# A change to a kernel

A Trainium2 kernel in Tile. Each change is traced through the code before it is run; then its result is given, and at the end why.

## The inputs

The reference program's inputs, by name, type and shape:

~~~text
x: float32 [4, 56, 56, 256]
L0_conv_wq: float32 [256, 256]
L0_conv_bq: float32 [256]
L0_conv_wk: float32 [256, 256]
L0_conv_bk: float32 [256]
L0_conv_wv: float32 [256, 256]
L0_conv_bv: float32 [256]
L0_conv_wo: float32 [256, 256]
L0_conv_bo: float32 [256]
L1_conv_global_feat: float32 [8, 256]
L1_conv_pos: float32 [8, 1024, 3]
L1_conv_W_adj: float32 [256, 256]
L1_conv_W_aff: float32 [256, 256]
L1_conv_b_aff: float32 [256]
L1_conv_ln_gamma: float32 [256]
L1_conv_ln_beta: float32 [256]
L2_conv_w_qkv: float32 [256, 768]
L2_conv_b_qkv: float32 [768]
L2_conv_w_proj: float32 [256, 256]
L2_conv_b_proj: float32 [256]
L2_conv_rpb0: float32 [4, 13, 13]
L2_conv_rpb1: float32 [4, 13, 13]
L3_conv_qkv_weight: float32 [768, 256]
L3_conv_qkv_bias: float32 [768]
L3_conv_proj_weight: float32 [256, 256]
L3_conv_proj_bias: float32 [256]
L3_conv_rel_bias_table: float32 [169, 8]
L3_conv_rel_index: int32 [2401]
~~~

## The kernel

This version passes the check below. Parts that the changes do not touch are left out, as marked.

~~~python
from contextlib import ExitStack
import numpy as np
import concourse.bass as bass
import concourse.tile as tile
from concourse import mybir
from concourse._compat import with_exitstack
from concourse.masks import make_identity
FP = mybir.dt.float32
I32 = mybir.dt.int32
AF = mybir.ActivationFunctionType
ALU = mybir.AluOpType
AX = mybir.AxisListType
# ... lines 13 to 15 left out
T = S * S
C = 256
P = 128
CC = C // P
# ... lines 20 to 22 left out
NCH = 7
CH = T // NCH
# ... lines 25 to 52 left out
    at = 0
# ... lines 54 to 68 left out
    out, at = {}, 0
# ... lines 70 to 78 left out
    out, at = {}, 0
# ... lines 80 to 99 left out
    for (a, b), (y0, (x0, x1), (r0, nr), (c0, n), nk, second, at) in types.items():
# ... lines 101 to 141 left out
def fused_blocks(ctx: ExitStack, tc: tile.TileContext, d: dict):
    nc = tc.nc
    out = d["out"]
    const = ctx.enter_context(tc.tile_pool(name="const", bufs=1))
# ... lines 146 to 173 left out
    bv0, bv2, bv3, baff, gamma, beta = (bc[:, i, :] for i in range(6))
# ... lines 175 to 197 left out
    with tc.tile_pool(name="setup", bufs=1) as sp:
        def toeplitz(dst, src, n, rows_q, first, mask):
# ... lines 200 to 205 left out
            for h in range(4):
# ... lines 207 to 211 left out
                step = 512 // n
                for k in range(0, nk, step):
# ... lines 214 to 217 left out
                    mv = mk.rearrange("p (k c) -> p k c", c=n)
                    mv = mv.to_broadcast([QT, kk, n]) if mv.shape[1] == 1 else mv[:, k:k + kk, :]
# ... lines 220 to 258 left out
    def group_stats(pool):
        st = pool.tile([P, CC, NCH, 6], FP, name="gn_st")
        mv = pool.tile([P, CC, 2], FP, name="gn_mv")
# ... lines 262 to 267 left out
        pm = ps_m()
# ... lines 269 to 278 left out
    def normalise(dst, src, gst, h):
        nc.vector.tensor_scalar(dst, src, gst[:, h, 0:1], gst[:, h, 1:2], ALU.subtract, ALU.mult)
    def project(w, col, rhs, n):
        pm = ps_m()
# ... lines 283 to 307 left out
            at = pool.tile([KP, 4 * QT], FP, tag="at", name="at", bufs=3)
# ... lines 309 to 338 left out
    def layer0():
        with tc.tile_pool(name="l0", bufs=1) as big, tc.tile_pool(name="l0w", bufs=2) as pool:
# ... lines 341 to 349 left out
                xn = pool.tile([P, CC, 8, PAD], FP, tag="xn", name="xn0")
# ... lines 351 to 371 left out
                xn = pool.tile([P, CC, 8 * PAD], FP, tag="xn", name="xnq0")
# ... lines 373 to 393 left out
    def layer1():
        with tc.tile_pool(name="l1", bufs=1) as big, tc.tile_pool(name="l1w", bufs=2) as pool:
# ... lines 396 to 398 left out
            for c in range(NCH):
                cols = slice(c * CH, (c + 1) * CH)
                x1 = pool.tile([P, CC, CH], FP, tag="x1", name="x1")
                sq = pool.tile([P, CC, CH], FP, tag="sq", name="sq", bufs=1)
# ... lines 403 to 421 left out
            for t in range(NT):
# ... lines 423 to 447 left out
                    at = pool.tile([QT, 4 * QT], FP, tag="at", name="at1", bufs=3)
# ... lines 449 to 465 left out
                mv = pool.tile([QT, 2], FP, tag="mv", name="mv1")
# ... lines 467 to 469 left out
                rstd = pool.tile([QT, 1], FP, tag="rstd", name="rstd")
# ... lines 471 to 482 left out
    def layer2():
        with tc.tile_pool(name="l2", bufs=1) as big, tc.tile_pool(name="l2w", bufs=2) as pool:
# ... lines 485 to 494 left out
            for c in range(NCH):
                n = min(10, S - 8 * c)
                xn = pool.tile([P, CC, 10 * S], FP, tag="xn", name="xn2")
                for h in range(CC):
                    normalise(xn[:, h, :n * S], xT[:, h, 8 * c * S:(8 * c + n) * S], gst, h)
# ... lines 500 to 506 left out
                for t0 in range(0, len(tiles), 4):
                    pm = ps_m()
                    sizes = []
                    for j, (slot, r, nr) in enumerate(tiles[t0:t0 + 4]):
# ... lines 511 to 513 left out
                        sizes.append(nr * S)
# ... lines 515 to 522 left out
                for slot, r0, nr in sets:
                    xp = pool.tile([P, CC, 2, 2, 4 * G2], FP, tag="xp", name="xp2", bufs=1)
                    for h in range(CC):
                        for a in range(2):
                            src = xT[:, h, r0 * S:(r0 + 2 * nr) * S].rearrange("p (i a j b) -> p a b i j", a=2, b=2, j=G2)
                            normalise(xp[:, h, a, :, :nr * G2].rearrange("p b (i j) -> p b i j", j=G2), src[:, a], gst, h)
# ... lines 529 to 537 left out
            for g in range(NCH):
                xn = pool.tile([P, CC, 10 * S], FP, tag="xn", name="xnq2")
# ... lines 540 to 542 left out
                for h in range(CC):
                    normalise(xn[:, h, :CH], xT[:, h, g * CH:(g + 1) * CH], gst, h)
# ... lines 545 to 549 left out
                for i in range(4):
# ... lines 551 to 554 left out
                    elif t >= NT - 2:
# ... lines 556 to 561 left out
                    a, b = divmod(i, 2)
# ... lines 563 to 565 left out
                    elif g == NCH - 1:
# ... lines 567 to 573 left out
                    for head in range(0, 4, 2):
                        mk = m1 if nr1 == 8 else m1e[:, :, e1:e1 + 7, :]
                        attend(pool, 8 * S, head, (
# ... lines 577 to 579 left out
                            [(u * QT, n, lambda h, slot=slot, n=n: v1[:n, slot, h * HD:(h + 1) * HD])
                             for u, (slot, n) in enumerate(vt1)],
                        ), po, sums)
                    for head in range(4, 8, 2):
                        attend(pool, 8 * S, head, (
# ... lines 585 to 587 left out
                            [(u * QT, n, lambda h, slot=slot, n=n: v2[:n, a, b, slot, (h - 4) * HD:(h - 3) * HD])
                             for u, (slot, n) in enumerate(vt2)],
# ... lines 590 to 598 left out
    def layer3(store_rows):
        with tc.tile_pool(name="l3", bufs=1) as big, tc.tile_pool(name="l3w", bufs=2) as pool:
            gst = group_stats(big)
            for wr in range(8):
# ... lines 603 to 610 left out
                xn = pool.tile([P, CC, WC], FP, tag="xn", name="xn3")
                for h in range(CC):
                    for w, x in pieces(xn[:, h, :].rearrange("p (w i j) -> p w i j", i=7, j=7), h):
                        normalise(w, x, gst, h)
# ... lines 615 to 635 left out
                for head in range(0, NH, 2):
# ... lines 637 to 652 left out
                    nc.gpsimd.tensor_tensor(lg, lg, mx.to_broadcast([98, 2, 4, 98]), ALU.subtract)
# ... lines 654 to 660 left out
                        at = pool.tile([98, WC], FP, tag="at", name="at3", bufs=3)
# ... lines 662 to 676 left out
                for _, n, r0 in rows:
                    store_rows(r0, n)
    for b in range(NIMG):
# ... lines 680 to 685 left out
        layer1()
# ... lines 687 to 689 left out
def direct_blocks(ctx: ExitStack, tc: tile.TileContext, d: dict, watch):
    nc = tc.nc
    const = ctx.enter_context(tc.tile_pool(name="dconst", bufs=1))
    dram = ctx.enter_context(tc.tile_pool(name="ddram", bufs=1, space=bass.MemoryType.DRAM))
    ps = None
    no_step = lambda: None
    stream_of = [[d["x"][b] for b in range(NIMG)]]
    stream_of += [[dram.tile([C, T], FP, name=f"x{l}_{b}") for b in range(NIMG)] for l in range(1, 4)]
# ... lines 698 to 706 left out
    bv0, bv2, bv3, baff, gamma, beta = (bc[:, i, :] for i in range(6))
# ... lines 708 to 717 left out
    def psum_tile(tag, bufs, banks=1):
        shape = [P, 512] if banks == 1 else [P, banks, 512]
        return ps.tile(shape, FP, tag=tag, name="ps_" + tag, bufs=bufs)
# ... lines 721 to 727 left out
    parts_of = [NCH, NB0, NCH, 2 * NSB]
    raw = [[const.tile([P, CC, n, 6], FP, name=f"st{l}_{b}") for b in range(NIMG)] for l, n in enumerate(parts_of)]
    stats, pending = {}, []
    seen_parts = {}
    def add_stats(l, b, i, x):
        if l < 4:
# ... lines 734 to 736 left out
            if seen_parts[l, b] == parts_of[l]:
                pending.extend(group_stats(l, b))
    def group_stats(l, b):
        st = raw[l][b]
        mv = const.tile([P, CC, 2], FP, name=f"mv{l}_{b}")
        gst = const.tile([P, CC, 2], FP, name=f"gst{l}_{b}")
        dv = const.tile([P, CC], FP, name=f"dv{l}_{b}")
        def channels():
            for h in range(CC):
                nc.vector.bn_aggr(out=mv[:, h, :], in_=st[:, h].rearrange("p a b -> p (a b)"))
        def mean():
            pm = ps_m()
            nc.tensor.matmul(pm[:, :CC], lhsT=group, rhs=mv[:, :, 0], start=True, stop=True)
            nc.vector.tensor_copy(gst[:, :, 0], pm[:, :CC])
            nc.vector.tensor_tensor(dv, mv[:, :, 0], gst[:, :, 0], ALU.subtract)
            nc.vector.tensor_tensor(dv, dv, dv, ALU.mult)
            nc.vector.tensor_tensor(dv, dv, mv[:, :, 1], ALU.add)
# ... lines 754 to 762 left out
    def step_stats():
        if pending:
            pending.pop(0)()
    def known(l, b):
        while (l, b) not in stats:
            pending.pop(0)()
        return stats[l, b]
    def normalise(dst, src, gst, h):
        nc.vector.tensor_scalar(dst, src, gst[:, h, 0:1], gst[:, h, 1:2], ALU.subtract, ALU.mult)
    def project(w, col, rhs, n):
        pm = ps_m()
# ... lines 774 to 783 left out
        pm = ps_m()
# ... lines 785 to 793 left out
    def value_tiles(v, a, c, n, xn, w, bias, dst):
        t0, t1 = c * n // P, (c + 1) * n // P if (c + 1) * n < T else -(-T // P)
        pm = ps_m()
        sizes = [min(P, T - t * P) for t in range(t0, t1)]
        mine = sizes[2 * a:2 * a + 2]
        for j, k in enumerate(mine):
# ... lines 800 to 803 left out
        for k in sorted(set(mine)):
            js = [j for j, kj in enumerate(mine) if kj == k]
# ... lines 806 to 819 left out
    def attend_quads(pool, units):
        def logits(w):
# ... lines 822 to 824 left out
            for u, (k, q, *_) in enumerate(w["pieces"]):
# ... lines 826 to 833 left out
            nc.gpsimd.tensor_tensor(ev[1], ev[1], w["emask"].to_broadcast([nk, 2, nu * nq]), ALU.mult)
        def products(w):
            nk, nq = w["nk"], w["nq"]
            for k in range(2):
                for u, (_, _, v, start, stop) in enumerate(w["pieces"]):
# ... lines 839 to 843 left out
        held, done = None, no_step
        for w in units:
            logits(w)
            done()
            w["fill"]()
            if held:
                products(held)
                done = held["done"]
            held = w
        done()
        products(held)
        held["done"]()
    def attend_pairs(pool, units):
        def logits(w):
# ... lines 858 to 861 left out
            for i, (k, q, _) in enumerate(w["quads"]):
# ... lines 863 to 866 left out
            for a in range(2):
# ... lines 868 to 873 left out
                else:
                    nc.scalar.activation(ev, sv, AF.Exp)
                    nc.gpsimd.tensor_tensor(parts(ev), parts(ev), w["emask"], ALU.mult)
                w["e"].append(e)
# ... lines 878 to 884 left out
        def products(w):
            nk, nq = w["nk"], w["nq"]
            for k in range(2):
                for i, (_, _, v) in enumerate(w["quads"]):
# ... lines 889 to 895 left out
        held = None
        for w in units:
            logits(w)
            if held:
                both(held)
            w["fill"]()
            if held:
                products(held)
                held["done"]()
            held = w
        both(held)
        products(held)
        held["done"]()
    def spread(units, steps):
        n = len(units)
        for i, w in enumerate(units):
            mine = steps[i * len(steps) // n:(i + 1) * len(steps) // n]
            w["fill"] = lambda mine=mine: [f() for f in mine]
            yield w
    def lazily(make, i, n):
        made = []
        return [lambda k=k: (made or made.extend(make(i)), made[k]()) for k in range(n)]
    hr = lambda j: slice(j * HD, (j + 1) * HD)
    def layer0(early, big, pool, brief):
        types, width = tile_types()
        xs, looks = {}, {}
        def load(r, held=xs, tag="x"):
            b, g = divmod(r, NCH)
            held[r] = brief.tile([P, CC, CH], FP, tag=tag, name="x0", bufs=3 if tag == "x" else 4)
            nc.sync.dma_start(out=held[r], in_=tokens_of(0, b, g * CH, CH))
        def first_look(r):
            add_stats(0, *divmod(r, NCH), looks.pop(r))
        q = {(0, i): brief.tile([P, CC, BT], FP, tag="q", name="q0", bufs=6) for i in range(3)}
        for r in (3, 4, 5, 6, 0, 1, 2):
            load(r, *(() if r < 3 else (looks, "xs")))
# ... lines 931 to 934 left out
        known(0, 0)
# ... lines 936 to 947 left out
        def prepare(r):
            c = r % NCH
            xn = xns[r] = brief.tile([P, CC, CH + P // 2], FP, tag="xn", name="xn0")
            x = xs.pop(r)
            at = left(c, CH)
            for h in range(CC):
                normalise(xn[:, h, at:at + CH], x[:, h, :], known(0, r // NCH), h)
# ... lines 955 to 958 left out
            if 3 < r + 2 < NIMG * NCH:
                load(r + 2)
        def project_rows(r):
            b, g = divmod(r, NCH)
            xn = xns.pop(r)
            at = left(g, CH)
            v = brief.tile([P, 4, C], FP, tag="v", name="v0", bufs=1)
            def values(a):
                value_tiles(v, a, g, CH, xn, wv, bv0, vd[b])
# ... lines 968 to 974 left out
            def queries(m):
                pm = project(wq, m * P, lambda h: xn[:, h, at:at + CH], CH)
                y = 8 * g
                while y < 8 * (g + 1):
# ... lines 979 to 985 left out
            return [lambda f=f, m=m: f(m) for f in (values, keys, queries) for m in range(2)]
        def pair(r, t):
            b, g = divmod(r, NB0)
            ty = (tile_type(g, NB0), tile_type(t, NTC))
            (r0, _), (x0, x1) = key_range(TR * g, TR * (g + 1)), COLS[t:t + 2]
            _, _, (_, nr), _, nk, second, at = types[ty]
            c0, n = key_range(x0, x1)
            nq = TR * (x1 - x0)
            kk = (kE if t in (0, NTC - 1) else kI)[:, :, t // 2].rearrange("p q r c -> p q (r c)")
            qq = q[b, g].rearrange("p q (r c) -> p q r c", c=S)[:, :, :, x0:x1]
            box = {}
            def gather():
                box["o"] = psum_tile("o", 2)
                box["v"] = pool.tile([P, 2, C], FP, tag="vp", name="vp0", bufs=3)
                src = vd[b][:, :]
                for u, k0 in enumerate((0, second)):
                    for p, y, x, rows, cols in row_runs(k0, nk, n):
                        nc.sync.dma_start(out=box["v"][p:p + rows * cols, u, :], in_=bass.AP(
                            src.tensor, src.offset + ((r0 + y) * S + c0 + x) * C, [[S * C, rows], [C, cols], [1, C]]))
            def finish():
                pv = box["o"][:, :4 * nq].rearrange("p (q k c) -> p q k c", q=CC, c=nq)
                rs = pool.tile([P, CC * QT], FP, tag="rs", name="rs0")[:, :CC * nq]
                rv = rs.rearrange("p (q c) -> p q c", q=CC)
                if ty == (1, 1):
                    nc.vector.reciprocal(rv, pv[:, :, 1, :])
                else:
                    nc.vector.tensor_tensor(
                        rv, pv[:, :, 1, :],
                        outside[:, 3 * ty[0] + ty[1]:3 * ty[0] + ty[1] + 1, :nq].to_broadcast([P, CC, nq]), ALU.add)
                    nc.vector.reciprocal(rv, rv)
                seen_by_row(pool, rs, NTC * r + t)
                nc.vector.tensor_tensor(
                    attns[r].rearrange("p q (r c) -> p q r c", c=S)[:, :, :, x0:x1],
                    pv[:, :, 0, :].rearrange("p q (r c) -> p q r c", c=x1 - x0),
                    rs.rearrange("p (q r c) -> p q r c", q=CC, c=x1 - x0), ALU.mult)
            def quad(hq):
# ... lines 1022 to 1024 left out
                return (keys, lambda j: qq[hr(j), hq],
                        lambda j, u: box["v"][:nk, u, (4 * hq + j) * HD:(4 * hq + j + 1) * HD])
            m = [m0t[:nk, a:a + 1, at:at + 2 * nq].rearrange("p (o i) c -> p o i c", o=1).to_broadcast([nk, 2, 2, 2 * nq])
                 for a in range(2)]
            return dict(quads=[quad(0), quad(1)], nk=nk, nq=nq, mask=m[0], emask=m[1], first=gather, done=finish,
                        o=lambda k, i: box["o"][:, (2 * i + k) * nq:(2 * i + k + 1) * nq])
        def project_out(r):
            b, g = divmod(r, NB0)
            x = pool.tile([P, CC, BT], FP, tag="xr", name="xr0")
            nc.sync.dma_start(out=x, in_=tokens_of(0, b, g * BT, BT))
            def step(m):
                pm = project(wo, m * P, lambda h: attns[r][:, h, :], BT)
                nc.vector.scalar_tensor_tensor(x[:, m, :], pm, bo0[:, m:m + 1], x[:, m, :], ALU.add, ALU.add)
                if m:
                    add_stats(1, b, g, x)
                    nc.sync.dma_start(out=tokens_of(1, b, g * BT, BT), in_=x)
            return [lambda m=m: step(m) for m in range(CC)]
        def stream():
            n = NIMG * NCH
            rows = []
            for c in range(2, n):
                rows += lazily(project_rows, c, 6)
                rows.append(lambda c=c: prepare(c + 1) if c + 1 < n else None)
            look_at = {}
            for b in range(NIMG - 1):
                for i in range(NCH):
                    look_at.setdefault(NB0 * b + min(i // 2 + (b == 0), 3), []).append((b + 1) * NCH + i)
            gone = 0
            for r in range(NIMG * NB0):
                b, g = divmod(r, NB0)
                to = min(len(rows), (7 * (7 * r + 12)) // 8)
                steps, gone = rows[gone:to], to
                steps += [lambda i=i: first_look(i) for i in sorted(looks)]
                steps.append(lambda r=r: [load(i, looks, "xs") for i in look_at.get(r + 1, [])])
                for i in range(3 if g > 3 or g == 0 else 0):
                    steps.insert(2 * i, step_stats)
                if r:
                    steps += table[:3]
                    if len(table) in (1, 2, 3):
                        steps.append(tables.close)
                    del table[:3]
                    at = (len(steps) + 1) // 2
                    steps[at:at] = project_out(r - 1)
                attns[r] = pool.tile([P, CC, BT], FP, tag="attn", name="attn0")
                yield from spread([pair(r, t) for t in range(NTC)], steps)
        for r in range(3):
            prepare(r)
            if r == 0:
                load(3)
            if r < 2:
                for step in project_rows(r):
                    step()
# ... lines 1077 to 1081 left out
        for step in project_out(NIMG * NB0 - 1):
            step()
    def layer1(early, big, pool, late, next_layer):
        NB, REST = divmod(T, P)
        NC4 = NB // 4
        nonlocal m_bufs
        m_bufs = 1
        w_aff = weight(early, "waff", C)
        acc = big.tile([P, NB, C + 1], FP, name="acc")
        racc = big.tile([P, C + 1], FP, name="racc")
        xnT = big.tile([P, CC, (NB + 1) * P], FP, name="xnT")
        xw = big.tile([P, NB + 1, C + 1], FP, name="xw")
        xdr = big.tile([P, CC, P], FP, name="xdr")
        offd = big.tile([P, P], FP, name="offd")
        nc.vector.tensor_scalar(offd, ident, -1.0, 1.0, ALU.mult, ALU.add)
        nc.vector.memset(xw[:, :, C:], -1.0)
        def tokens(b, c, ps_a=ps_m):
            tiles = range(4 * c, min(4 * c + 4, NB + 1))
            k, m = P, len(tiles)
# ... lines 1101 to 1119 stand in the diff
                    for h in range(CC):
                        nc.tensor.matmul(pm[:k, i:i + 1], lhsT=sq[:, h, i * P:i * P + k], rhs=ones[:, 0:1],
                                         start=(h == 0), stop=(h == CC - 1))
                nc.vector.tensor_scalar_max(rn[:k, :m, 0], pm[:k, :m], TINY * TINY)
                nc.gpsimd.tensor_tensor(rn[:k, :m, 0], rn[:k, :m, 0], mhalf[:k, 0:1].to_broadcast([k, m]), ALU.pow)
                nc.gpsimd.tensor_tensor(
                    dg[:k, :m, :k], ident[:k, :k].rearrange("p (o q) -> p o q", o=1).to_broadcast([k, m, k]),
                    rn[:k, :m, :].to_broadcast([k, m, k]), ALU.mult)
            def values(i0):
                pm = ps_a()
                mm = min(2, m - i0)
                for i in range(i0, i0 + mm):
                    for h in range(CC):
                        nc.tensor.matmul(pm[:k, (i - i0) * C:(i - i0 + 1) * C], lhsT=box["x"][:, h, i * P:i * P + k],
                                         rhs=w_aff[:, h, :], start=(h == 0), stop=(h == CC - 1))
                evac(i0 // 2, xw[:k, 4 * c + i0:4 * c + i0 + mm, :C],
                     pm[:k, :mm * C].rearrange("p (a b) -> p a b", b=C))
            def unit_length():
                pm = ps_a()
                nc.tensor.matmul(pm[:, :n].rearrange("p (m k) -> p m k", k=k), lhsT=ones[:k, :], rhs=box["dg"][:k, :m, :k],
                                 start=True, stop=True)
                nc.vector.tensor_tensor(xnT[:, :, 4 * c * P:4 * c * P + n], box["x"][:, :, :n],
                                        pm[:, :n].rearrange("p (o k) -> p o k", o=1).to_broadcast([P, CC, n]), ALU.mult)
# ... lines 1143 to 1149 stand in the diff
            xd[j] = pool.tile([P, CC, P], FP, tag="xd", name="xd", bufs=3)
            for h in range(CC):
                nc.gpsimd.tensor_scalar_mul(xd[j][:, h, :], xnT[:, h, j * P:(j + 1) * P], adj[:, h:h + 1])
        def logits(b, j, first, last):
            n = (last - first) * P
            s = psum_tile("s", 2)
            for h in range(CC):
                nc.tensor.matmul(s[:, :n], lhsT=xd[j][:, h, :], rhs=xnT[:, h, first * P:last * P],
                                 start=(h == 0), stop=(h == CC - 1))
            e = pool.tile([P, 512], FP, tag="e", name="e1", bufs=3)
            nc.scalar.activation(e[:, :n], s[:, :n], AF.Exp, scale=5.0)
            if first == j:
# ... lines 1162 to 1167 stand in the diff
            else:
                touched.add((b, i))
                copy(acc[:, i, :], pv[:, :C + 1])
        def rest_logits(q):
            s = psum_tile("s", 2)
# ... lines 1173 to 1181 left out
            for h in range(CC):
                nc.tensor.matmul(s[:REST, :REST], lhsT=xdr[:, h, :REST], rhs=xnT[:, h, NB * P:NB * P + REST],
                                 start=(h == 0), stop=(h == CC - 1))
            own = pool.tile([REST, REST], FP, tag="own", name="own", bufs=1)
            nc.scalar.activation(own, s[:REST, :REST], AF.Exp, scale=5.0)
            nc.gpsimd.tensor_tensor(own, own, offd[:REST, :REST], ALU.mult)
            return e, own
        def rest_transposed(e):
            at = pool.tile([P, 512], FP, tag="at", name="at1")
# ... lines 1191 to 1195 left out
        def rest_products(b, q, e, own, at):
            po = psum_tile("o", 2)
            for i in range(4):
                pv = [psum_tile("v", 2) for a in range(2)]
                for a in range(2):
                    half = slice(a * REST, (a + 1) * REST)
                    nc.tensor.matmul(pv[a][:, :C + 1], lhsT=e[half, i * P:(i + 1) * P], rhs=xw[half, NB, :], start=True, stop=True)
                for a in range(2):
                    add_up(b, 8 * q + 4 * a + i, pv[a], (nc.vector.tensor_copy, nc.scalar.copy)[a])
# ... lines 1205 to 1210 stand in the diff
                nc.vector.tensor_copy(racc, po[:, :C + 1])
            else:
                nc.vector.tensor_tensor(racc, racc, po[:, :C + 1], ALU.add)
        def transposed(b, j, first, last, e):
            at = pool.tile([P, 512], FP, tag="at", name="at1")
# ... lines 1216 to 1224 left out
        def products(b, j, first, last, e, at):
# ... lines 1226 to 1229 left out
            def by_row(i):
                nc.tensor.matmul(out[j][:, :C + 1], lhsT=e[:, col(i)] if i == j else at[:, col(i)],
                                 rhs=xw[:, i, :], start=(i == j), stop=(i == NB - 1))
# ... lines 1233 to 1236 left out
            rows = list(range(first, last))
            if first == j:
                by_row(rows.pop(0))
            for n, i in enumerate(others):
# ... lines 1241 to 1246 stand in the diff
        def residual(b, c):
            if (b, c) not in xr and c < NCH:
                xr[b, c] = late.tile([P, CC, CH], FP, tag="xr", name="xr1", bufs=3)
                nc.sync.dma_start(out=xr[b, c], in_=tokens_of(1, b, c * CH, CH))
            return xr.get((b, c))
        def finish(b, j):
            n = P if j < NB else REST
            y = late.tile([P, C + 1], FP, tag="y", name="y", bufs=5) if j < NB else y_rest
            u = pool.tile([P, C], FP, tag="u", name="u")
            rd = pool.tile([P, 1], FP, tag="rd", name="rd")
            nc.gpsimd.tensor_tensor(u[:n], xw[:n, j, :C], baff[:n], ALU.add)
            if j < NB:
                nc.vector.tensor_tensor(y, out[j][:, :C + 1], acc[:, j, :], ALU.add)
            else:
                nc.vector.tensor_copy(y[:n], racc[n:])
                nc.vector.tensor_tensor(y[:n], y[:n], racc[:n], ALU.add)
            nc.vector.reciprocal(rd[:n], y[:n, C:])
            y = y[:n, :C]
            nc.vector.scalar_tensor_tensor(y, y, rd[:n], u[:n], ALU.mult, ALU.add)
            st = pool.tile([P, 6], FP, tag="st", name="st1")
            mv = pool.tile([P, 2], FP, tag="mv", name="mv1")
            nc.vector.bn_stats(out=st[:n], in_=y)
            nc.vector.bn_aggr(out=mv[:n], in_=st[:n])
# ... lines 1270 to 1279 stand in the diff
                    nc.tensor.transpose(pt[:, h * n:(h + 1) * n], y[:, h * P:(h + 1) * P], ident[:n, :n])
                pt = pt[:, :CC * n].rearrange("p (h q) -> p h q", h=CC)
                t0 = j * P
                while t0 < j * P + n:
                    c = t0 // CH
                    t1 = min(j * P + n, (c + 1) * CH)
                    x = residual(b, c)
                    xv = x[:, :, t0 - c * CH:t1 - c * CH]
                    nc.vector.tensor_tensor(xv, xv, pt[:, :, t0 - j * P:t1 - j * P], ALU.add)
                    full[b, c] = full.get((b, c), 0) + t1 - t0
                    if full[b, c] == CH:
# ... lines 1291 to 1296 stand in the diff
            if b == 0:
                units += [(b, None, q) for q in range(2)]
            for j in range(NB):
                units += [(b, j, i, min(i + 4, NB)) for i in range(j, NB, 4)]
                if j == 0:
                    units.append((b, None, 2))
                if b + 1 < NIMG and 0 <= j - 20 < 2:
                    units.append((b + 1, None, j - 20))
# ... lines 1305 to 1324 stand in the diff
        def replace(b, c):
# ... lines 1326 to 1333 stand in the diff
                for c in (NC4, 2 * w[2], 2 * w[2] + 1):
                    now((w[0], c))
                return rest_logits(w[2])
            now((w[0], (w[3] - 1) // 4))
            return logits(*w)
        e = begin(units[0])
        for k, w in enumerate(units):
            b, j, first = w[:3]
            if first == j:
# ... lines 1343 to 1346 left out
                if (b, j) == (NIMG - 2, 8):
                    small += [(done + 20, step, None) for step in next_layer()]
# ... lines 1349 to 1354 left out
            if j is None:
                rest_products(b, first, *e, at)
                done += 4
                if first == NC4 // 2 - 1:
                    last_add = finish(b, NB)
            else:
# ... lines 1361 to 1369 stand in the diff
        xs = held["xs"] = {}
        def load(i):
            b, c = divmod(i, 2 * NSB)
            xs[i] = early.tile([P, CC, WC2], FP, tag="x", name="x2")
            nc.sync.dma_start(out=xs[i], in_=tokens_of(2, b, c * WC2, WC2))
        held["load"] = load
        load(0)
        held["w"] = weight(early, "wqkv2", 3 * C)
        bias = held["bias"] = early.tile([P, 4, w1 + w2], FP, name="bias2", bufs=1)
        for a in (1, 0):
            nc.sync.dma_start(out=bias[:, 2 * a:2 * a + 2, :], in_=d["bias2"][:, 2 * a:2 * a + 2, :])
        def exponential(h, i):
            part = bias[:, h, i * (w1 + w2) // 3:(i + 1) * (w1 + w2) // 3]
            nc.scalar.activation(part, part, AF.Exp)
        return [lambda h=h, i=i: exponential(h, i) for h in (2, 3) for i in range(3)]
    def layer2(held, big, pool, brief, last_steps):
        nonlocal m_bufs
        m_bufs = 2
        xs, load, w_qkv, bias = (held[n] for n in ("xs", "load", "w", "bias"))
# ... lines 1389 to 1396 left out
        def prepare(i):
            b, c = divmod(i, 2 * NSB)
            x = xs.pop(i)
            if i + 1 < NIMG * 2 * NSB:
                load(i + 1)
            xn = xns[i] = brief.tile([P, CC, 448], FP, tag="xn", name="xn2")
            at = left(c, WC2)
            for h in range(CC):
                normalise(xn[:, h, at:at + WC2], x[:, h, :], known(2, b), h)
# ... lines 1406 to 1409 left out
        def project_rows(i):
            b, c = divmod(i, 2 * NSB)
            xn = xns.pop(i)
# ... lines 1413 to 1417 left out
            def values(a):
                value_tiles(v, a, c, WC2, xn, w_qkv[:, :, 2 * C:], bv2, vd[b])
# ... lines 1420 to 1439 left out
            return [lambda f=f, m=m: f(m) for f in (values, keys, queries) for m in range(2)]
        def pair(r, m, i):
            im, g = divmod(r, NSB)
            box = {}
# ... lines 1444 to 1451 left out
            else:
                n, y, at0 = G2, g, w1
                a, b = divmod(i, 2)
# ... lines 1455 to 1457 left out
            _, ways, (_, nr), nc_, nk, second, at = (types2 if m else types1)[tile_type(y, n // TR), 0 if m else i % 2]
# ... lines 1459 to 1463 left out
            def gather():
                box["o"] = psum_tile("o", 2)
                box["v"] = pool.tile([P, 2, 2, P], FP, tag="vp", name="vp2", bufs=3)
                src = vd[im][:, :]
                for t in range(2):
# ... lines 1469 to 1473 left out
                    for u, k0 in enumerate((0, second)):
                        for p, ky, kx, rows, some in row_runs(k0, nk, nc_):
                            nc.sync.dma_start(out=box["v"][p:p + rows * some, t, u, :], in_=bass.AP(
                                src.tensor, src.offset + v0 + ky * sr + kx * sc, [[sr, rows], [sc, some], [1, P]]))
            def finish():
                pv = box["o"][:, :4 * nq].rearrange("p (t k c) -> p t k c", t=2, c=nq)
                rs = pool.tile([P, 2 * QT], FP, tag="rs", name="rs2")[:, :2 * nq]
                nc.vector.reciprocal(rs.rearrange("p (t c) -> p t c", t=2), pv[:, :, 1, :])
                seen_by_row(pool, rs, NIMG * NB0 * NTC + 8 * r + 4 * m + i)
                dst = view(attns[r])
                if cols[0][1] == cols[1][0]:
                    nc.vector.tensor_tensor(
                        dst[:, :, cols[0][0]:cols[1][1]].rearrange("p r (t c) -> p t r c", t=2),
                        pv[:, :, 0, :].rearrange("p t (r c) -> p t r c", c=nw),
                        rs.rearrange("p (t r c) -> p t r c", t=2, c=nw), ALU.mult)
                else:
                    for t, (x0, x1) in enumerate(cols):
                        nc.vector.tensor_tensor(dst[:, :, x0:x1], pv[:, t, 0, :].rearrange("p (r c) -> p r c", c=nw),
                                                rs[:, t * nq:(t + 1) * nq].rearrange("p (r c) -> p r c", c=nw), ALU.mult)
            def quad(t):
# ... lines 1494 to 1496 left out
                return keys, lambda j: qq[hr(j), :, cols[t][0]:cols[t][1]], lambda j, u: box["v"][:nk, t, u, hr(j)]
# ... lines 1498 to 1500 left out
            return dict(quads=[quad(0), quad(1)], nk=nk, nq=nq, mask=both(0), emask=both(2), first=gather, done=finish,
                        o=lambda k, t: box["o"][:, (2 * t + k) * nq:(2 * t + k + 1) * nq])
        def project_out(r):
            b, g = divmod(r, NSB)
            def step(y, m, box={}):
                c = 2 * g + y
                if m == 0:
                    box["x"] = pool.tile([P, CC, WC2], FP, tag="xr", name="xr2")
                    nc.sync.dma_start(out=box["x"], in_=tokens_of(2, b, c * WC2, WC2))
                x = box["x"]
                pm = project(w_p, m * P, lambda h: attns[r][:, h, y * WC2:(y + 1) * WC2], WC2)
                nc.vector.scalar_tensor_tensor(x[:, m, :], pm, bp2[:, m:m + 1], x[:, m, :], ALU.add, ALU.add)
                if m:
                    add_stats(3, b, c, x)
                    nc.sync.dma_start(out=tokens_of(3, b, c * WC2, WC2), in_=x)
            return [lambda m=m, y=y: step(y, m) for y in range(2) for m in range(CC)]
        def stream():
            n = NIMG * NSB
            for r in range(n):
                attns[r] = pool.tile([P, CC, 2 * WC2], FP, tag="attn", name="attn2")
                work = [[] for _ in range(8)]
                for y, i in enumerate((2 * r + 3, 2 * r + 4)):
                    if i < 2 * n:
                        v0, v1, k0, k1, q0, q1 = lazily(project_rows, i, 6)
                        for a, steps in enumerate(((v0, k0), (v1, q0), (k1,), (q1,))):
                            work[4 * y + a] += steps
                    if i + 1 < 2 * n:
                        work[4 * y + 3].append(lambda i=i: prepare(i + 1))
                if r:
                    for u, step in zip((2, 3, 6, 7), project_out(r - 1)):
                        work[u].append(step)
                for u in (1, 4, 5):
                    work[u].append(step_stats)
                for u, w in enumerate(pair(r, m, i) for i in range(4) for m in range(2)):
                    w["fill"] = lambda steps=work[u]: [f() for f in steps]
                    yield w
        prepare(0)
        for i in range(3):
            prepare(i + 1)
            for step in project_rows(i):
                step()
                if i and last_steps:
                    last_steps.pop(0)()
        for step in last_steps:
            step()
        attend_pairs(pool, stream())
        for step in project_out(NIMG * NSB - 1):
            step()
    m3d = dram.tile([98, 2, NH, 4, 98], FP, name="m3d")
    def table_steps(big, pool):
# ... lines 1551 to 1580 left out
        def mask(ty):
# ... lines 1582 to 1585 left out
            mv = m.rearrange("p (q j) k -> p q j k", j=4)[:, :, 2:4]
            nc.scalar.activation(mv, mv, AF.Exp)
# ... lines 1588 to 1590 left out
    def check_sizes(pool):
        pos = pool.tile([P, d["pos"].shape[1]], FP, name="pos")
        nc.sync.dma_start(out=pos, in_=d["pos"])
        nc.vector.tensor_tensor(pos, pos, pos, ALU.mult)
        nc.vector.tensor_scalar(pos, pos, POS_MAX ** 2, 2 * SUM_MAX, ALU.is_gt, ALU.mult)
        nc.vector.tensor_reduce(watch[1][:, 2 * CC:2 * CC + 1], pos, AX.X, ALU.add)
        nc.vector.tensor_tensor(pos[:, :CC], adj, adj, ALU.mult)
        nc.vector.tensor_scalar(pos[:, :CC], pos[:, :CC], ADJ_MAX ** 2, 2 * SUM_MAX, ALU.is_gt, ALU.mult)
        nc.vector.tensor_reduce(watch[1][:, 2 * CC + 1:], pos[:, :CC], AX.X, ALU.add)
    def layer3(early, big, pool, brief):
        def image_rows(wr):
            return [(0, 7, 7 * wr + 3)] if wr < 7 else [(0, 4, S - 4), (4, 3, 0)]
        def transfer(l, r, x, out):
            b, wr = divmod(r, 8)
# ... lines 1605 to 1608 left out
        def load(r):
            xs[r] = early.tile([P, CC, WC], FP, tag="x", name="x3")
            transfer(3, r, xs[r], 0)
        load(0)
        w_qkv = weight(early, "wqkv3", 3 * C)
# ... lines 1614 to 1622 left out
        def prepare(r):
            x = xs.pop(r)
            if r + 1 < NIMG * 8:
                load(r + 1)
            xn = xns[r] = early.tile([P, CC, WC], FP, tag="xn", name="xn3")
            for h in range(CC):
                for w, xv in parts(xn[:, h, :], x[:, h, :]):
                    normalise(w, xv, known(3, r // 8), h)
        def project_rows(r):
            xn = xns.pop(r)
# ... lines 1633 to 1642 left out
            def values(a):
                value_rows(v, a, 98, xn, w_qkv[:, :, 2 * C:], bv3)
            return [lambda f=f, m=m: f(m) for m in range(2) for f in (keys, queries, values)]
        def quad(r, hq):
            b, wr = divmod(r, 8)
            qT, kT, v = qkv[r]
            box = {}
            def output(k, u):
                if k + u == 0:
                    box["o"] = psum_tile("o", 1, 2)
                return box["o"][:, k, u * 98:(u + 1) * 98]
            def finish():
                rs = pool.tile([P, WC], FP, tag="rs", name="rs3")
                nc.vector.reciprocal(rs, box["o"][:, 1, :WC])
                seen(rs)
                nc.vector.scalar_tensor_tensor(attns[r][:, hq, :], box["o"][:, 0, :WC], 1.0, rs, ALU.mult, ALU.mult,
                                               accum_out=watch[2][:, 2 * r + hq:2 * r + hq + 1])
# ... lines 1660 to 1665 left out
            return dict(pieces=[piece(u) for u in range(4)], nk=98, nq=98, width=WC, mask=mk[:, 0:2, :],
                        emask=mk[:, 2:4, :], sum=watch[2][:98, i:i + 1], o=output, first=no_step, done=finish)
        def project_out(r):
            x = pool.tile([P, CC, WC], FP, tag="xr", name="xr3")
            transfer(3, r, x, 0)
            def step(m):
                pm = project(w_p, m * P, lambda h: attns[r][:, h, :], WC)
                pr = pool.tile([P, WC], FP, tag="pr", name="pr3")
                nc.scalar.activation(pr, pm, AF.Identity, bias=bp3[:, m:m + 1])
                for w, xv in parts(pr, x[:, m, :]):
                    nc.gpsimd.tensor_tensor(xv, xv, w, ALU.add)
                if m:
                    transfer(4, r, x, 1)
            return [lambda m=m: step(m) for m in range(CC)]
        def stream():
            n = NIMG * 8
            for r in range(n):
# ... lines 1683 to 1685 left out
                for hq in range(CC):
                    steps = out[hq:hq + 1] + rows[3 * hq:3 * hq + 3]
                    if hq and r + 2 < n:
                        steps.append(lambda r=r: prepare(r + 2))
                    steps.append(step_stats)
                    w = quad(r, hq)
                    w["fill"] = lambda steps=steps: [f() for f in steps]
# ... lines 1693 to 1695 left out
        for step in project_rows(0):
            step()
        attend_quads(pool, stream())
        for r in range(NIMG * 8 - 2, NIMG * 8):
            for step in project_out(r):
                step()
    E = mybir.EngineType
    def run(l, layer, fixed, kinds):
        nonlocal ps
        with ExitStack() as pools:
            own = [pools.enter_context(pool_of(l, k)) for k in kinds]
            ps = pools.enter_context(tc.tile_pool(name=f"dpsum{l}", bufs=2, space=PSUM, reuse_waits="tile"))
            if fixed:
                pools.enter_context(tc.manual_schedule(engines=fixed))
            return layer(own)
    def pool_of(l, k):
        return tc.tile_pool(name=f"d{l}" + ("e", "", "w", "l")[k], bufs=(2, 1, 2, 2)[k],
                            side="right" if l % 2 else "left", reuse_waits="tile")
    run(0, lambda own: layer0(*own), None, range(4))
# ... lines 1715 to 1721 stand in the diff
    nc = tc.nc
    n = len(watch)
    t = pool.tile([P, n + 2], FP, name="bounds")
    for i, w in enumerate(watch):
        nc.vector.tensor_reduce(t[:, i:i + 1], w, AX.X, ALU.add)
    nc.vector.tensor_tensor(t[:, :n], t[:, :n], t[:, :n], ALU.mult)
# ... lines 1728 to 1734 left out
def _bias2(rpb, n):
    types, width = window_types(n)
    m = np.full((P, 4, width), NEG, np.float32)
    for y1, tiles, (r0, _), nc_, nk, second, at in types.values():
        for x1, x2 in tiles:
            qr, qc = np.divmod(np.arange(TR * (x2 - x1)), x2 - x1)
            y, x, c0 = y1 + qr, x1 + qc, window_range(x1, x2, n)[0]
            y0, x0 = np.clip(y - 3, 0, n - 7), np.clip(x - 3, 0, n - 7)
            for u, k0 in enumerate((0, second)):
                kr, kc = np.divmod(k0 + np.arange(nk), nc_)
                ky, kx = (r0 + kr)[:, None], (c0 + kc)[:, None]
                ok = (ky >= y0) & (ky <= y0 + 6) & (kx >= x0) & (kx <= x0 + 6)
# ... lines 1747 to 1751 left out
def _arrays(i):
# ... lines 1753 to 1763 left out
    b2, b3 = np.asarray(i["L2_conv_b_qkv"]), np.asarray(i["L3_conv_qkv_bias"])
    g["vec"] = f(np.stack([col(v) for v in (
        i["L0_conv_bk"], i["L0_conv_bo"], b2[C:2 * C], i["L2_conv_b_proj"], b3[C:2 * C], i["L3_conv_proj_bias"],
        np.diagonal(np.asarray(i["L1_conv_W_adj"])), i["L0_conv_bq"], b2[:C], b3[:C])], axis=1))
    g["bc"] = f(np.stack([np.asarray(v) for v in (
        i["L0_conv_bv"], b2[2 * C:], b3[2 * C:], i["L1_conv_b_aff"], i["L1_conv_ln_gamma"], i["L1_conv_ln_beta"])]))
# ... lines 1770 to 1804 left out
~~~

## The check

Each version is built for the chip and then run in the instruction-level simulator with its race detector on. The run must end, and the outputs must be finite and agree with the reference within bounds. A version can fail by a data race, a semaphore race, a deadlock, NaN or inf, wrong values, a read of memory that it has not written, or a refusal by the build. The simulator fills memory that was never written with NaN and refuses most reads of bytes that still belong to an earlier tile. Tile gives a tile its slot at its first write; tiles of one tag take their slots in the order in which the code first writes them, while other ready work may be reordered; a deadlock over slots is found when the kernel is built.

## Change 1, to the kernel above

~~~diff
--- before.py
+++ after.py
@@ -1101,19 +1101,19 @@
             n = m * P
             box = {}
             def load():
-                x = early.tile([P, CC, 512], FP, tag="x", name="x1")
+                x = box["x0"] = early.tile([P, CC, 512], FP, tag="x", name="x1")
                 if c < NC4:
                     nc.sync.dma_start(out=x[:, :, :n], in_=tokens_of(1, b, 4 * c * P, n))
                 else:
                     for i in range(2):
                         nc.sync.dma_start(out=x[:, :, i * REST:(i + 1) * REST], in_=tokens_of(1, b, NB * P, REST))
-                x1 = box["x"] = early.tile([P, CC, 512], FP, tag="xn", name="xn1")
-                sq = box["sq"] = x
-                for h in range(CC):
-                    normalise(x1[:, h, :n], x[:, h, :n], known(1, b), h)
-                nc.scalar.activation(sq[:, :, :n], x1[:, :, :n], AF.Square)
+                box["x"] = early.tile([P, CC, 512], FP, tag="xn", name="xn1")
+            def normal(h):
+                normalise(box["x"][:, h, :n], box["x0"][:, h, :n], known(1, b), h)
+                if h:
+                    nc.scalar.activation(box["x0"][:, :, :n], box["x"][:, :, :n], AF.Square)
             def lengths():
-                pm, sq = ps_a(), box["sq"]
+                pm, sq = ps_a(), box["x0"]
                 rn = early.tile([P, 4, 1], FP, tag="rn", name="rn")
                 dg = box["dg"] = early.tile([P, 4, P], FP, tag="dg", name="dg", bufs=1)
                 for i, t in enumerate(tiles):
@@ -1143,7 +1143,7 @@
                 if c == NC4:
                     for h in range(CC):
                         nc.gpsimd.tensor_scalar_mul(xdr[:, h, :], xnT[:, h, NB * P:], adj[:, h:h + 1])
-            return [load, lengths] + [lambda i=i: values(i) for i in range(0, m, 2)] + [unit_length]
+            return [load], [lambda h=h: normal(h) for h in range(CC)], [lengths] + [lambda i=i: values(i) for i in range(0, m, 2)] + [unit_length]
         xd, out, xr = {}, {}, {}
         y_rest = late.tile([REST, C + 1], FP, name="yr", bufs=1)
         def scaled(j):
@@ -1162,6 +1162,15 @@
                 nc.gpsimd.tensor_tensor(e[:, :P], e[:, :P], offd, ALU.mult)
             return e
         touched = set()
+        ticks, due = [], []
+        ticked = 0
+        def tick():
+            nonlocal ticked
+            ticked += 1
+            if due and due[0][0] <= ticked:
+                due.pop(0)[1]()
+            elif ticks:
+                ticks.pop(0)()
         def add_up(b, i, pv, copy=nc.vector.tensor_copy):
             if (b, i) in touched:
                 nc.vector.tensor_tensor(acc[:, i, :], acc[:, i, :], pv[:, :C + 1], ALU.add)
@@ -1205,6 +1214,7 @@
                 for a in range(2):
                     nc.tensor.matmul(po[a * REST:(a + 1) * REST, :C + 1], lhsT=at[:, i * P + a * REST:i * P + (a + 1) * REST],
                                      rhs=xw[:, 8 * q + 4 * a + i, :], start=(i == 0), stop=(i == 3 and (a == 1 or own is None)))
+                tick()
             if own is not None:
                 nc.tensor.matmul(po[:REST, :C + 1], lhsT=own, rhs=xw[:REST, NB, :], start=False, stop=True)
             if q == 0:
@@ -1241,6 +1251,7 @@
                 by_column(i)
                 if n:
                     by_row(rows.pop(0))
+                tick()
             for i in rows:
                 by_row(i)
         full = {}
@@ -1270,10 +1281,16 @@
             nc.vector.tensor_scalar_add(mv[:n, 1:2], mv[:n, 1:2], LN_EPS)
             rstd = pool.tile([P, 1], FP, tag="rstd", name="rstd")
             nc.gpsimd.tensor_tensor(rstd[:n], mv[:n, 1:2], mhalf[:n, 0:1], ALU.pow)
-            nc.vector.tensor_scalar(y, y, mv[:n, 0:1], rstd[:n], ALU.subtract, ALU.mult)
-            nc.gpsimd.tensor_tensor(y, y, gamma[:n], ALU.mult)
-            nc.gpsimd.tensor_tensor(y, y, beta[:n], ALU.add)
-            nc.vector.scalar_tensor_tensor(y, y, 0.01, y, ALU.mult, ALU.max)
+            def normal():
+                nc.vector.tensor_scalar(y, y, mv[:n, 0:1], rstd[:n], ALU.subtract, ALU.mult)
+                nc.gpsimd.tensor_tensor(y, y, gamma[:n], ALU.mult)
+                nc.gpsimd.tensor_tensor(y, y, beta[:n], ALU.add)
+            def leaky():
+                nc.vector.scalar_tensor_tensor(y, y, 0.01, y, ALU.mult, ALU.max)
+                if j < NB:
+                    small.append((done + 3, add, None))
+                    if j == NB - 1:
+                        small.append((done + 3, last_add, None))
             def add():
                 pt = ps_m()
                 for h in range(CC):
@@ -1291,6 +1308,8 @@
                         add_stats(2, b, c, x)
                         nc.sync.dma_start(out=tokens_of(2, b, c * CH, CH), in_=x)
                     t0 = t1
+            due.extend([(ticked + 2, normal), (ticked + 5, leaky)])
+            due.sort(key=lambda a: a[0])
             return add
         units = []
         for b in range(NIMG):
@@ -1305,20 +1324,29 @@
         turn = iter(range(6 * (NC4 + 1)))
         fresh = [tokens(0, c, lambda: psum_tile(*(("v", 2), ("o", 2), ("t", 1), ("s", 2))[next(turn) % 4])) for c in range(NC4 + 1)]
         for c in range(2):
-            fresh[c].pop(0)()
+            fresh[c][0].pop()()
         for c in range(NC4 + 1):
-            for step in fresh[c]:
+            for step in fresh[c][1] + fresh[c][2]:
                 step()
             if c + 2 <= NC4:
-                fresh[c + 2].pop(0)()
+                fresh[c + 2][0].pop()()
         small, done = [], 0
+        normals = {}
+        def ready(chunk):
+            for step in normals.pop(chunk, []):
+                if step in ticks:
+                    ticks.remove(step)
+                    step()
         def small_step():
-            for i, (when, step, _) in enumerate(small):
+            for i, (when, step, chunk) in enumerate(small):
                 if when <= done:
                     small.pop(i)
+                    if chunk:
+                        ready(chunk)
                     return step()
             step_stats()
         def now(chunk):
+            ready(chunk)
             for item in [a for a in small if a[2] == chunk]:
                 small.remove(item)
                 item[1]()
@@ -1326,8 +1354,9 @@
             if b < NIMG:
                 for item in [a[2] for a in small if a[2]]:
                     now(item)
-                load, *steps = tokens(b, c)
+                (load,), normals[b, c], steps = tokens(b, c)
                 load()
+                ticks.extend([no_step] * 4 + normals[b, c])
                 small[:0] = [(done + 8, step, (b, c)) for step in steps]
         def begin(w):
             if w[1] is None:
@@ -1361,9 +1390,10 @@
                 products(*w, e, at)
                 done += w[3] - first
                 if w[3] == NB:
-                    adds = [finish(b, j)] + ([last_add] if j == NB - 1 else [])
-                    small += [(done + 6, add, None) for add in adds]
+                    finish(b, j)
             e = ahead
+        while ticks or due:
+            tick()
         return [step for _, step, _ in small]
     (types1, w1), (types2, w2) = window_types(S), window_types(G2)
     def layer2_ahead(early, held):
@@ -1715,7 +1745,7 @@
     with pool_of(2, 0) as early, ExitStack() as ends:
         late = ends.enter_context(pool_of(1, 3))
         held = {}
-        last_steps = run(1, lambda own: layer1(*own, late, lambda: layer2_ahead(early, held)), {E.PE}, range(3))
+        last_steps = run(1, lambda own: layer1(*own, late, lambda: layer2_ahead(early, held)), {E.PE, E.DVE}, range(3))
         run(2, lambda own: layer2(held, *own, last_steps), None, range(1, 4))
     run(3, lambda own: layer3(*own), {E.PE, E.DVE, E.Activation, E.Pool}, range(4))
 def unsafe(tc, pool, watch, flag):
~~~

### Trace

1. Hunks in order.
 - `tokens`: `load` now only issues the DMA and creates the `xn` tile. The two `normalise` calls and the Square move to `normal(h)`. `lengths` reads `box["x0"]`. The return value becomes three lists.
 - New `ticks`, `due`, `ticked` and `tick()`.
 - `tick()` is called once per `i` in `rest_products` and once per `others` entry in `products`.
 - `finish`: its tail becomes `normal` and `leaky`, queued in `due` at `ticked + 2` and `ticked + 5`. Tags `mv` and `rstd` therefore live longer.
 - Prologue: indexes the three lists.
 - `normals`, `ready`, `small_step`, `now`, `replace`: run the delayed normalisation before its chunk's steps.
 - Main loop: `finish(b, j)` alone, adds queued from `leaky`, then `while ticks or due: tick()`.
 - `run(1, ...)`: fixed engines become `{E.PE, E.DVE}`.

2. Prologue. NC4: `CH = T // NCH` and `cols` of `8*S` give T = 7·8·S = S², so S = 56, T = 3136, CH = 448. Then `NB, REST = divmod(3136, 128)` gives 24 and 64, and NC4 = 6. `fresh[0][0].pop()()` and `fresh[1][0].pop()()` load chunks 0 and 1 into the two `x` slots. For c = 0, `fresh[0][1] + fresh[0][2]` runs both normals, then lengths, values and unit_length; `fresh[2]` loads afterwards. The last use of chunk 0's `x` and `xn` tiles is then already emitted, so slot order follows code order. The last trip, c = 6, loads nothing. Closed.

3. Are `box["x"]` and `box["x0"]` written before `lengths` and `unit_length` read them in the main loop? `(load,), normals[b, c], steps = tokens(b, c)` unpacks a one-element list, and `load()` runs at once, setting both entries. The Square runs when `h` is 1, after both halves of `xn` are normalised. A step leaves `small` either through `small_step`, with `if chunk: ready(chunk)`, or through `now`, which calls `ready(chunk)` first. `ready` runs whatever remains in `ticks` and removes it. The four `no_step` entries only delay. A chunk (b, c) is a non-empty tuple, so the truth test is right. Closed by `ready(chunk)`.

4. Names in the closures. `leaky` reads `small`, `done` and `last_add`, all variables of `layer1`; `small` and `done` are assigned before the first `finish`, and `last_add`, read only when `j == NB - 1`, is set when `first == NC4 // 2 - 1`, that is q = 2, just after j = 0. `y` in the closures is the rebound `y[:n, :C]`. `j` is an argument of `finish`, so each closure keeps its own. Closed.

5. Operands. `tensor_scalar` still takes `mv[:n, 0:1]` and `rstd[:n]` as fp32 scalars from SBUF; nothing new touches PSUM from Pool. Each instruction is the same as before, only placed elsewhere. No legality issue arises.

6. How many `mv` tiles can be alive? `mv = pool.tile([P, 2], FP, tag="mv", name="mv1")` carries no `bufs`. `pool` is kind 2 in `range(3)`, and `bufs=(2, 1, 2, 2)[k]` gives 2 slots. Formerly the last reader, the `tensor_scalar`, was emitted inside the same `finish`. Now it sits in `normal`, emitted at a later `tick`. So a third `finish` before the first one's `normal` would need a third slot. The question is whether three finishes can fall within too few ticks.

7. Ticks per column. `products` ticks once per entry of `others`. The definition of `others` is left out, but `by_row(rows.pop(0))` handles `first == j` on its own and `by_column` is the mirrored half, so it holds the blocks of the unit other than j: 23 − j ticks per column in all. First trip: j = 0 has 23 ticks, so any `normal` queued before it is out long before that column's `finish`. Middle, j = 12: 11 ticks, fine. Late columns: j = 19 has 4, j = 20 has 3, j = 21 has 2, j = 22 has 1, j = 23 has none.

8. An earlier image. `if b + 1 < NIMG and 0 <= j - 20 < 2` puts a rest unit with 4 ticks after columns 20 and 21. Column 21's `normal` comes out within those four ticks. Then finishes 22 and 23 hold two slots, and the next image's column 0 drains them over its 23 ticks. No third tile there.

9. The last image, b = NIMG − 1: that condition is false, so no rest units follow. Let `ticked` be X at finish(19), giving normal19 at X+2 and leaky19 at X+5.
 - Column 20: ticks X+1 to X+3; normal19 is emitted at X+2. finish(20) queues normal20 at X+5 and leaky20 at X+8.
 - Column 21: ticks X+4 and X+5. `tick` pops only one item; at X+5 the stable sort leaves leaky19 first. finish(21) takes mv19's slot, queues normal21 at X+7.
 - Column 22: tick X+6 emits normal20. finish(22) takes mv20's slot and queues normal22 at X+8.
 - Column 23: no tick. finish(23) emits `bn_aggr(out=mv[:n], ...)` at once, while normal21 is still in `due`, because `ticked` is X+6.

10. Could something unseen emit normal21 sooner? `due` is popped only in `tick`, a new name, so unchanged lines that are left out cannot call it. The diff shows two call sites and the final drain. `ready` empties `ticks` only. Column 23 is the last unit, so normal21 is emitted by `while ticks or due: tick()`, after finish(23).

11. Does that order matter? The third `mv` tile gets its slot at its first write, the `bn_aggr` of column 23 on VectorE. Its slot is that of mv21, whose release depends on all its accessors, including normal21's `tensor_scalar`, also on VectorE. With PE alone fixed, the scheduler could have moved normal21 ahead. The last hunk fixes `{E.PE, E.DVE}` through `tc.manual_schedule`, so VectorE follows code order: `bn_aggr` of 23 stands before normal21 and waits for a slot only normal21 can free. That closes a cycle on one queue. `rstd`, also two slots, has the same lifetime; its writer is on Pool, whose order is free.

12. Remaining places. `y` with `bufs=5`: y18's `leaky` is emitted by about X+1 and its add follows from `small`; the calls of `small_step` are left out, so this count is not settled. `y_rest` has one slot; finish(b, NB) is once per image. The `xd` and `e` tags and the PSUM tags `s`, `o`, `t` and `v` keep their code order.

13. Weighing. The renamed normalisation steps close through `ready`. The cycle over `mv` needs only the printed bufs, the tick counts and the fixed VectorE order; it falls at the end of the last image and does not depend on data. One assumption is that naming VectorE in `manual_schedule` pins it to code order; the tick counts also rest on step 7's reading of `others`. The forecast is a slot deadlock, found when the kernel is built.

Verdict before the run: it deadlocks (chance of passing: 5 in 100).

### Result

The version deadlocked.

~~~text
DeadlockException: Deadlock detected!
Tile mv1_22965 (needed by I-22967, InstBNStatsAggregate from kernel.py::1280) is waiting for a slot of tag 'mv' of pool 'd1w' (bufs=2); all of that tag's slots are held by mv1_22911, mv1_22948.
Tile xn2_23060 (needed by I-23063, InstTensorCopy from kernel.py::1438) is waiting for a slot of tag 'xn' of pool 'd2l' (bufs=2); all of that tag's slots are held by xn2_23015, xn2_23020.
Tile x2_23127 (needed by I-23128, InstDMACopy from kernel.py::1404) is waiting for a slot of tag 'x' of pool 'd2e' (bufs=2); all of that tag's slots are held by x2_23018, x2_23058.
Tile xr2_24560 (needed by I-24561, InstDMACopy from kernel.py::1539) is waiting for a slot of tag 'xr' of pool 'd2w' (bufs=2); all of that tag's slots are held by xr2_23934, xr2_24245.
Tile ps_m_23050 (needed by I-23051, InstMatmult from kernel.py::775) is waiting for a slot of tag 'm' of pool 'dpsum2' (bufs=2); all of that tag's slots are held by ps_m_23036, ps_m_23043.
If the tiles on a line above must be live at the same time, raise bufs= for their tag or give some of them another tag.
  line 1831, in kernel: nc = _build(arrays)
  line 1815, in _build: with tile.TileContext(nc) as tc:
~~~

## Trying a fix

Steps 9 and 11 found this. `mv1_22965` is column 23's tile, wanted by its `bn_aggr`; `mv1_22911` and `mv1_22948` are those of columns 21 and 22. Three slots are needed; `rstd` spans the same delay and gets the same count.

~~~diff
--- before.py
+++ after.py
@@ -1276,9 +1276,9 @@
             nc.vector.scalar_tensor_tensor(y, y, rd[:n], u[:n], ALU.mult, ALU.add)
             st = pool.tile([P, 6], FP, tag="st", name="st1")
-            mv = pool.tile([P, 2], FP, tag="mv", name="mv1")
+            mv = pool.tile([P, 2], FP, tag="mv", name="mv1", bufs=3)
             nc.vector.bn_stats(out=st[:n], in_=y)
             nc.vector.bn_aggr(out=mv[:n], in_=st[:n])
             nc.vector.tensor_scalar_add(mv[:n, 1:2], mv[:n, 1:2], LN_EPS)
-            rstd = pool.tile([P, 1], FP, tag="rstd", name="rstd")
+            rstd = pool.tile([P, 1], FP, tag="rstd", name="rstd", bufs=3)
             nc.gpsimd.tensor_tensor(rstd[:n], mv[:n, 1:2], mhalf[:n, 0:1], ALU.pow)
             def normal():
~~~

At finish(23) only columns 21, 22 and 23 hold `mv` and `rstd`, so three slots suffice and `bn_aggr` no longer waits for a later VectorE instruction. The added space is a few bytes per partition, padding aside. The `y` tile of column 23 had already found a slot, since the same `finish` writes it on VectorE ahead of the `bn_aggr` that waits. The layer 2 lines of the message are likely consequences; a second fault behind them is the main risk. Chance of passing: 85 in 100.

The patched version passed the check.

The run confirms that three slots for `mv` suffice in the check and that no second fault lay behind the layer 2 lines; the patched version was not run on a chip. The patch cures the fault and keeps the whole change, at the price of one more slot for each tag. The run did not test the `rstd` hunk alone, so its need is not proven. Emitting `normal` of column 21 before `finish` of column 23 would be another place to mend.

## Why change 1 failed

A tile gets its slot at its first write, as stated with the check, and `{E.PE, E.DVE}` keeps VectorE in code order. A write therefore cannot wait for a slot that only a later instruction of its own queue frees.

Before the change, the last reader of `mv` stood inside the same `finish`, ahead of the next column's write, and only `E.PE` was fixed, so two slots were enough.

On a chip. The build stops while the instructions are being ordered, so no program exists and nothing reaches a chip.

The trace in hindsight. Steps 9 to 11 decided it. The recount gives the same ticks, including leaky18 at X+1, which step 9 omits without effect.

Step 7 rested on `others`, whose definition is left out; step 11 assumed that `manual_schedule` pins VectorE to code order. The message fits both, but it does not name the columns, so the matching of tiles to columns 21 to 23 is an inference. `rstd`, also raised in step 11, is not named by the message.

Step 12 left the count of `y` open, because calls of `small_step` are left out. The message lists no wait on `y`, which the same `finish` writes before its `bn_aggr`. The patched version passed with `bufs=5` for `y` unchanged, so that count held in the check.

To carry over. When a tile's last reader is deferred on an engine that is kept in code order, count the tag's live tiles at each later first write, above all where the loop shortens to its end, and compare with `bufs`.
